# A change to a kernel

A Trainium2 kernel in raw Bass. Each change is traced through the code before it is run; then its result is given, and at the end why.

## The inputs

From the reference program:

~~~python
kernel_name = 'mk_gnn_resnorm_d1_gnn_r8_0db782'
_drawn_inputs = setup_inputs
def setup_inputs(seed: int=0):
    np.random.seed(seed)
    _w = jnp.asarray
    def _rec_inputs():
        import jax
        import jax.numpy as jnp
        _gk = jax.random.key(seed)
        x = -0.0001006 + 1 * jax.random.normal(jax.random.fold_in(_gk, 1), (6250, 96), jnp.float32)
        src = jax.random.randint(jax.random.fold_in(_gk, 2), (100000,), 0, 6250, jnp.int32)
        dst = jax.random.randint(jax.random.fold_in(_gk, 3), (100000,), 0, 6250, jnp.int32)
        _o = jnp.argsort(dst, stable=True)
        src = src[_o]
        dst = dst[_o]
        edge_attr_96 = 5.93493e-05 + 1.00006 * jax.random.normal(jax.random.fold_in(_gk, 11), (100000, 96), jnp.float32)
        return (x, src, dst, edge_attr_96)
    x, src, dst, edge_attr_96 = _rec_inputs()
    def _L0_gnn_setup():
        import jax, jax.numpy as jnp
        import numpy as np
        N_NODES = 6250
        N_EDGES = 100000
        IN_DIM = 96
        NUM_HEADS = 8
        HEAD_DIM = IN_DIM // NUM_HEADS
        key = jax.random.key(seed)
        ks = jax.random.split(key, 11)
        s = 1.0 / np.sqrt(IN_DIM)
        return {'x': jax.random.normal(ks[0], (N_NODES, IN_DIM), dtype=jnp.float32), 'edge_index': jax.random.randint(ks[1], (2, N_EDGES), 0, N_NODES, dtype=jnp.int64), 'edge_attr': jax.random.normal(ks[2], (N_EDGES, IN_DIM), dtype=jnp.float32), 'Wq': jax.random.normal(ks[3], (IN_DIM, IN_DIM), dtype=jnp.float32) * s, 'bq': jax.random.normal(ks[4], (IN_DIM,), dtype=jnp.float32) * s, 'Wk': jax.random.normal(ks[5], (IN_DIM, IN_DIM), dtype=jnp.float32) * s, 'bk': jax.random.normal(ks[6], (IN_DIM,), dtype=jnp.float32) * s, 'We': jax.random.normal(ks[7], (IN_DIM, IN_DIM), dtype=jnp.float32) * s, 'be': jax.random.normal(ks[8], (IN_DIM,), dtype=jnp.float32) * s, 'Wv': jax.random.normal(ks[9], (IN_DIM, IN_DIM), dtype=jnp.float32) * s, 'bv': jax.random.normal(ks[10], (IN_DIM,), dtype=jnp.float32) * s}
    _L0_gnn_all = _L0_gnn_setup()
    _L0_gnn_in = {k: v for k, v in _L0_gnn_all.items() if k in ('Wq', 'bq', 'Wk', 'bk', 'We', 'be', 'Wv', 'bv')}
    del _L0_gnn_all
    return {'x': x, 'src': src, 'dst': dst, 'edge_attr_96': edge_attr_96, 'L0_gnn_Wq': _L0_gnn_in['Wq'], 'L0_gnn_bq': _L0_gnn_in['bq'], 'L0_gnn_Wk': _L0_gnn_in['Wk'], 'L0_gnn_bk': _L0_gnn_in['bk'], 'L0_gnn_We': _L0_gnn_in['We'], 'L0_gnn_be': _L0_gnn_in['be'], 'L0_gnn_Wv': _L0_gnn_in['Wv'], 'L0_gnn_bv': _L0_gnn_in['bv']}
def setup_inputs(seed=0):
    import zlib
    import numpy as np
    out = dict(_drawn_inputs(seed))
    spreads = {}
    factors = {}
    for name, (base, spread) in spreads.items():
        noise = np.random.default_rng([zlib.crc32(name.encode()), seed]).standard_normal(out[name].shape)
        drawn = base * np.exp(spread * noise) if base else spread * noise
        out[name] = jnp.asarray(drawn.astype(out[name].dtype))
    for name, factor in factors.items():
        out[name] = (out[name] * factor).astype(out[name].dtype)
    return out
~~~

## The kernel

This version passes the check below. Parts that the changes do not touch are left out, as marked.

~~~python
import concourse.bass as bass
from concourse import mybir
from contextlib import ExitStack
P = 128
N = 6250
E = 100000
D = 96
H = 8
HD = D // H
DA = D + 1
T = 8
GE = T * P
NB = 96
TAIL_TILES = (8, 4, 2)
NG = NB + len(TAIL_TILES)
NW = -(-N // P)
NR = (NW + 1) * P
ML = D + H
EPS_Z = 1e-6
EPS_LN = 1e-5
U = 8
TURNS = NB // U
XG = 4
KV_CHUNKS = (4, 6, 10, 10, 8, 6, 4, 2)
Q_CHUNKS = (10, 10, 10, 10, 5, 5)
OT = NW
QB = 5
RB = 5
NX = NR + RB * P - P
ZT = 9
# ... lines 31 to 36 stand in the diff
def chunked(sizes):
# ... lines 38 to 44 stand in the diff
    q_table = nc.dram_tensor("q_table", (NR, 3 * D), bf16, kind="Internal").ap()
    rel_table = nc.dram_tensor("rel_table", (NG, GE), bf16, kind="Internal").ap()
    range_table = nc.dram_tensor("range_table", (NG, 2), f32, kind="Internal").ap()
    acc_table = nc.dram_tensor("acc_table", (NX, ML), f32, kind="Internal").ap()
    ctx = ExitStack()
    with ctx:
        def sb(name, shape, dt):
            return ctx.enter_context(nc.sbuf_tensor(name, shape, dt))
        def ps(name, shape, dt):
            return ctx.enter_context(nc.psum_tensor(name, shape, dt))
        sems = []
        def sem(name):
            sems.append(ctx.enter_context(nc.semaphore(name)))
            return sems[-1]
        wn = sb("wn", [DA, 3 * D], f32)
        we = sb("we", [DA, D], f32)
        xt = sb("xt", [P, NR], f32)
        kv = sb("kv", [P, U, T, 2 * D], f32)
        kv_stage = kv[:].rearrange("p s t f -> p (s t) f")[:, 0:NR // P]
        q_parts = sb("q_parts", [P, NR // P, 3, D], bf16)
        q_rest = sb("q_rest", [P, 2, QB, D], f32)
        zeros = sb("zeros", [P, ZT * ML], f32)
        xg = sb("xg", [P, XG, T, D], f32)
# ... lines 68 to 75 left out
        cut_int = sb("cut_int", [P, TURNS], i32)
        checks = sb("checks", [P, 16], f32)
        base_all = sb("base_all", [P, NG], f32)
        base_int = sb("base_int", [P, NG], i32)
        left_int = sb("left_int", [P, 1], i32)
        window = sb("window", [P, 1], f32)
        rel_group = sb("rel_group", [NG, GE], bf16)
# ... lines 83 to 88 stand in the diff
        qwin = sb("qwin", [P, 2, 3, D], bf16)
        pick = sb("pick", [P, 2, GE], bf16)
        place = sb("place", [P, 2, T1, P], f32)
        qk = sb("qk", [P, T, D], f32)
        qke = sb("qke", [P, T, D], f32)
        logit = sb("logit", [P, T * H], f32)
        clipped = sb("clipped", [P, 2, T * H], f32)
        msg = sb("msg", [P, 2, T, ML], f32)
        accs = sb("accs", [P, 4, ML], f32)
# ... lines 98 to 105 left out
        rz = sb("rz", [P, 2, 3, H], f32)
        yw = sb("yw", [P, 3, D], f32)
        outw = sb("outw", [P, 3, D], f32)
        bn = sb("bn", [P, 3, 6], f32)
        stat = sb("stat", [P, 3, 2], f32)
# ... lines 111 to 123 stand in the diff
        ids_made, ids_up, zero_set = sem("ids_made"), sem("ids_up"), sem("zero_set")
        kv_mm, kv_up, kv_out = sem("kv_mm"), sem("kv_up"), sem("kv_out")
        q_mm, q_hi, q_r, q_mid, q_up = sem("q_mm"), sem("q_hi"), sem("q_r"), sem("q_mid"), sem("q_up")
        q_out = sem("q_out")
        acc_zeroed = sem("acc_zeroed")
        range_up, range_out, range_in = sem("range_up"), sem("range_out"), sem("range_in")
        tables_chain, tables_up, rel_out = sem("tables_chain"), sem("tables_up"), sem("rel_out")
        idx_in = [sem(f"idx_in{i}") for i in range(U)]
        xg_in = [sem(f"xg_in{i}") for i in range(XG)]
        turned, turned_up, conv_mm, conv_up = sem("turned"), sem("turned_up"), sem("conv_mm"), sem("conv_up")
        kv_in = [sem(f"kv_in{i}") for i in range(U)]
        ea_in = [sem(f"ea_in{i}") for i in range(2)]
        rel_in = [sem(f"rel_in{i}") for i in range(4)]
        qwin_in = [sem(f"qwin_in{i}") for i in range(2)]
        evac_done, acc_out = sem("evac_done"), sem("acc_out")
        hb_in, xb_in, ob_out = sem("hb_in"), sem("xb_in"), sem("ob_out")
        batch_steps, squared, batch_root = sem("batch_steps"), sem("squared"), sem("batch_root")
        xlast_in, last_out, ob_free = sem("xlast_in"), sem("last_out"), sem("ob_free")
        e_done, q_done, sum_done = sem("e_done"), sem("q_done"), sem("sum_done")
        pick_done, place_done = sem("pick_done"), sem("place_done")
        qk_done, qke_done, logit_done = sem("qk_done"), sem("qke_done"), sem("logit_done")
        clip_done, msg_done = sem("clip_done"), sem("msg_done")
# ... lines 146 to 154 stand in the diff
            with eng.Fori(1, TURNS - 1) as r:
                for k in range(U):
                    body(r, k, U + k)
# ... lines 158 to 163 stand in the diff
            def load_idx(eng, g):
                eng.dma_start(idx[:, g % U], src[g]).then_inc(idx_in[g % U], 16)
            def load_ea(eng, r, k):
                eng.dma_start(ea[0:D, k % 2], eaT[bass.ds(U * r + k, 1)].rearrange("o d e -> (o d) e")
                              ).then_inc(ea_in[k % 2], 16)
            def load_windows(eng, r, k):
                base = eng.value_load(base_int[0:1, bass.ds(U * r + k, 1)], min_val=0, max_val=NR - P)
                eng.dma_start(qwin[:, k % 2].rearrange("p s d -> p (s d)"), q_table[bass.ds(base, P), :]
                              ).then_inc(qwin_in[k % 2], 16)
            with nc.Block() as block:
                @block.sync
                def _(sp):
                    if first:
                        sp.dma_start(wn[:], w_node).then_inc(w_in, 16)
                        for c, (tile, size) in enumerate(chunked(KV_CHUNKS)):
                            cols = slice(tile * P, (tile + size) * P)
                            sp.dma_start(xt[0:D, cols], xT[:, cols]).then_inc(xt_in[c], 16)
                            if c == 0:
                                sp.dma_start(xt[D:DA, :], ones).then_inc(ones_in, 16)
                            if c == 1:
                                sp.dma_start(dstg[:], dst_group).then_inc(dst_in, 16)
                                sp.dma_start(dstp[:], dst_tile).then_inc(dst_in, 16)
                        sp.dma_start(we[:], w_edge).then_inc(we_in, 16)
                        for s in range(2):
                            sp.dma_start(ea[D:DA, s], ones[:, 0:GE]).then_inc(we_in, 16)
                        for c, (tile, size) in enumerate(chunked(KV_CHUNKS)):
# ... lines 190 to 195 left out
                            if c == 2:
                                sp.wait_ge(range_out, 16)
                                sp.dma_start(ranges_all[:].rearrange("p g c -> p (g c)"),
                                             range_table.rearrange("g c -> (g c)").unsqueeze(0)
                                             .broadcast_to([P, NG * 2])).then_inc(range_in, 16)
# ... lines 201 to 208 left out
                    if first:
                        for c, (tile, size) in enumerate(chunked(Q_CHUNKS)):
# ... lines 211 to 213 left out
                            sp.dma_start(q_table[tile * P:(tile + size) * P, :].rearrange("(p t) f -> p t f", p=P),
                                         q_parts[:, tile:tile + size].rearrange("p t s d -> p t (s d)")
                                         ).then_inc(q_out, 16)
                        sp.wait_ge(q_out, 16 * len(Q_CHUNKS))
# ... lines 218 to 227 left out
                    def base_of(g):
                        return sp.value_load(base_int[0:1, bass.ds(g, 1)], min_val=0, max_val=NR - P)
                    def batch_out(r):
                        base = sp.value_load(cut_int[0:1, bass.ds(r - 1, 1)], min_val=0, max_val=NR - P)
                        sp.wait_ge(fin_done, r)
                        sp.dma_start(out[bass.ds(base, RB * P), :].rearrange("(p t) d -> p (t d)", p=P),
                                     ob[:].rearrange("p t d -> p (t d)")).then_inc(ob_out, 16)
                    def windows(r, k, at):
# ... lines 236 to 241 stand in the diff
                            sp.sem_inc(stores_begun, 1)
                        if first and k == CUT + 1:
                            sp.wait_ge(hb_in, 16 * (r + 1))
                            sp.sem_inc(stores_begun, 1)
                        sp.wait_ge(evac_done, g + 1)
                        sp.dma_start(acc_table[bass.ds(base, P), :], accs[:, k % 4]).then_inc(acc_out, 16)
                        if first and k == CUT + 1 and at >= U:
                            batch_out(r)
                            sp.wait_ge(ob_out, 16 * r)
                            sp.sem_inc(ob_free, 1)
                        if first and k == CUT:
                            base = sp.value_load(cut_int[0:1, bass.ds(r, 1)], min_val=0, max_val=NR - P)
                            if at >= U:
                                sp.wait_ge(batch_steps, BATCH_STEPS * r - BATCH_STEPS + 4)
                                sp.sem_inc(stores_begun, 1)
# ... lines 257 to 263 left out
                    if first:
                        sp.sem_inc(ob_free, 1)
                    engine_turns(sp, windows)
                    bases = [base_of(NB - 2), base_of(NB - 1), base_of(NB)]
                    if first:
                        for n in range(3):
                            sp.dma_start(xlast[:, n], xrows[bass.ds(bases[n], P), :]).then_inc(xlast_in, 16)
                        batch_out(TURNS)
                        sp.wait_ge(ob_out, 16 * TURNS)
                        for n in range(2):
# ... lines 274 to 276 left out
                            sp.dma_start(out[bass.ds(bases[n], P), :], outw[:, n]).then_inc(last_out, 16)
                        sp.wait_ge(last_out, 32)
                    sp.wait_ge(acc_out, 16 * NB)
                    if first:
                        sp.wait_ge(last_fin, 3)
                        sp.dma_start(out[bass.ds(bases[2], P), :], outw[:, 2]).then_inc(last_out, 16)
                    sp.wait_ge(evac_done, NB + 1)
                    sp.dma_start(acc_table[bass.ds(bases[2], P), :], accs[:, NB % 4]).then_inc(acc_out, 16)
                    sp.wait_ge(acc_out, 16 * (NB + 1))
                    if first:
                        sp.wait_ge(last_out, 48)
                @block.gpsimd
                def _(pool):
                    if first:
                        nc.gpsimd.iota(node_id[:], pattern=[[0, 1]], base=0, channel_multiplier=1,
# ... lines 292 to 297 stand in the diff
                        g = U * r + k
                        if at >= U:
                            pool.wait_ge(msg_done, g - U + 1)
                        if first and at == XG:
# ... lines 302 to 308 stand in the diff
                            else:
                                pool.indirect_dma_start(kv[:, k, t], None, kv_table, sources
                                                        ).then_inc(kv_in[k], 16)
                    engine_turns(pool, gathers)
# ... lines 313 to 318 stand in the diff
                            pool.wait_ge(xg_in[s], 16 * T)
                    nc.gpsimd.dma_reset()
                @block.tensor
                def _(pe):
                    if first:
                        pe.wait_ge(w_in, 16)
                        pe.wait_ge(ones_in, 16)
                        for c, (tile, size) in enumerate(chunked(KV_CHUNKS)):
                            pe.wait_ge(xt_in[c], 16)
                            nodes = xt[0:DA, tile * P:(tile + size) * P].rearrange("d (p t) -> d t p", t=size)
                            for t in range(0, size, 2):
# ... lines 330 to 332 left out
                                for j in range(2):
                                    last = nc.tensor.matmul(kv_banks[n % 4][:, j * 2 * D:(j + 1) * 2 * D],
                                                            nodes[:, t + j], wn[:, 0:2 * D],
                                                            start=True, stop=True)
                                last.then_inc(kv_mm, 1)
                        pe.wait_ge(kv_up, NR // P // 2)
                        for tile, size in chunked(Q_CHUNKS):
                            nodes = xt[0:DA, tile * P:(tile + size) * P].rearrange("d (p t) -> d t p", t=size)
                            for t in range(0, size, QB):
# ... lines 342 to 344 left out
                                for j in range(QB):
                                    last = nc.tensor.matmul(q_banks[n % 4][:, j * D:(j + 1) * D],
                                                            nodes[:, t + j], wn[:, 2 * D:3 * D],
                                                            start=True, stop=True)
                                last.then_inc(q_mm, 1)
                        pe.wait_ge(we_in, 48)
                        pe.wait_ge(q_r, NR // P // QB)
                    def to_edges_q(r, k, at):
# ... lines 353 to 357 left out
                        for t in range(tiles(at)):
                            for s in range(3):
                                last = nc.tensor.matmul(
# ... lines 361 to 363 left out
                        last.then_inc(q_done, 1)
                    def to_edges_e(r, k, at):
                        g = U * r + k
# ... lines 367 to 369 left out
                        for t in range(tiles(at)):
                            last = nc.tensor.matmul(
# ... lines 372 to 400 stand in the diff
                            pe.wait_ge(xg_in[n // 2], 16 * T)
                            if n >= 4:
                                pe.wait_ge(turned_up, n - 3)
                            for t in range(4):
                                last = nc.tensor.transpose(turn_banks[n % 4][0:D, t * P:(t + 1) * P],
                                                           xg[:, n // 2, 4 * (n % 2) + t], identity[:])
                            last.then_inc(turned, 1)
                        def convert(g):
                            turned_x = xt[0:DA, g * GE:(g + 1) * GE]
                            for b in range(T // 2):
# ... lines 411 to 415 left out
                                for j in range(2):
                                    last = nc.tensor.matmul(conv_banks[n % 2][:, j * 2 * D:(j + 1) * 2 * D],
                                                            turned_x[:, (2 * b + j) * P:(2 * b + j + 1) * P],
                                                            wn[:, 0:2 * D], start=True, stop=True)
                                last.then_inc(conv_mm, 1)
                        for g in range(XG - 1):
                            convert(g)
                        pe.wait_ge(turned_up, 2 * XG)
                    to_edges_e(0, 0, 0)
                    to_edges_q(0, 0, 0)
                    if first:
                        convert(XG - 1)
                        pe.wait_ge(conv_up, T // 2 * XG)
                    engine_turns(pe, products)
                @block.scalar
                def _(act):
                    for g in range(XG):
                        load_idx(act, g)
                    if first:
                        nc.scalar.preload_act_table_set("natural_log_exp_and_others")
                        for n in range(NR // P // 2):
                            if 8 <= n < 8 + U - XG:
# ... lines 438 to 446 left out
                    if first:
# ... lines 448 to 454 left out
                        for n in range(NR // P // QB):
# ... lines 456 to 458 left out
                            nc.scalar.activation(q_parts[:, n * QB:(n + 1) * QB, 1], q_rest[:, n % 2],
                                                 ACT.Copy).then_inc(q_mid, 1)
                    if first:
                        for n in range(2 * XG):
                            act.wait_ge(turned, n + 1)
                            nc.scalar.activation(xt[0:D, n * 4 * P:(n + 1) * 4 * P], turn_banks[n % 4][0:D, :],
                                                 ACT.Copy).then_inc(turned_up, 1)
                        for g in range(XG):
                            load_idx(act, U + g)
                        act.wait_ge(kv_out, 16 * len(KV_CHUNKS))
                        for n in range(T // 2 * XG):
                            act.wait_ge(conv_mm, n + 1)
                            nc.scalar.activation(
                                kv[:, 2 * n // T, 2 * n % T:2 * n % T + 2],
# ... lines 473 to 478 stand in the diff
                    def batch_rstd(r):
                        act.wait_ge(batch_steps, BATCH_STEPS * r - BATCH_STEPS + 9)
# ... lines 481 to 483 left out
                    def last_rstd(n, count):
# ... lines 485 to 487 left out
                        act.wait_ge(last_log, n + 1)
                        nc.scalar.activation(spread[:, 2, held], spread[:, 1, held], ACT.Exp, scale=-0.5
# ... lines 490 to 495 stand in the diff
                        if first and at == NB + 1:
                            last_rstd(0, 2)
                        if 1 <= at <= NB:
# ... lines 499 to 505 stand in the diff
                                batch_square(r)
                            if k == 4:
                                batch_rstd(r)
                        if at < NG:
# ... lines 510 to 512 left out
                            nt = tiles(at)
                            nc.scalar.activation(ps_wt[:, 0:nt * H], clipped[:, k % 2, 0:nt * H], ACT.Exp
                                                 ).then_inc(exp_done, 1)
                            if at >= 2:
                                act.wait_ge(sum_done, g - 1)
# ... lines 518 to 523 stand in the diff
                            load_ea(act, r, k + 2)
                            load_windows(act, r, k + 2)
# ... lines 526 to 537 stand in the diff
                    def link(ins):
                        chained[0] += 1
# ... lines 540 to 546 stand in the diff
                        nc.vector.memset(zeros[:], 0.0).then_inc(zero_set, 1)
                        dve.wait_ge(dst_in, 32)
                        nc.vector.tensor_reduce(ranges[:, 0:1], dstg[:], AX.X, ALU.min)
# ... lines 550 to 552 left out
                        nc.vector.tensor_tensor(ranges[:, 1:2], ranges[:, 2:3], ranges[:, 0:1],
                                                ALU.subtract).then_inc(range_up, 1)
# ... lines 555 to 604 left out
                    dve.sem_inc(tables_up, 1)
                    if first:
                        def remainder(n):
# ... lines 608 to 610 left out
                            nc.vector.scalar_tensor_tensor(
# ... lines 612 to 614 left out
                                op0=ALU.mult, op1=ALU.subtract).then_inc(q_r, 1)
                        remainder(0)
                        for n in range(NR // P // QB):
# ... lines 618 to 620 left out
                            nc.vector.tensor_tensor(q_parts[:, n * QB:(n + 1) * QB, 2], q_rest[:, n % 2],
                                                    q_parts[:, n * QB:(n + 1) * QB, 1],
                                                    ALU.subtract).then_inc(q_up, 1)
                    def make_pick(r, k, at):
# ... lines 625 to 628 left out
                        nc.vector.tensor_scalar(pick[:, k % 2], rel[:, k % 4], node_id[:], None,
                                                ALU.is_equal).then_inc(pick_done, 1)
                    def make_place(r, k, at):
                        g = U * r + k
                        np_ = T1 if at <= NB else tiles(at)
                        if at >= 2:
                            dve.wait_ge(sum_done, g - 1)
                        nc.vector.tensor_tensor(
# ... lines 637 to 642 stand in the diff
                        else:
                            dve.wait_ge(batch_steps, BATCH_STEPS * r - BATCH_STEPS + n)
                        yh = yb[:].rearrange("p t (h d) -> p t h d", h=H)
                        if n == 0:
                            ins = nc.vector.tensor_scalar(rzb[:, 0], hb[:, :, D:ML], EPS_Z, None, ALU.add)
# ... lines 648 to 680 left out
                        else:
# ... lines 682 to 684 left out
                            dve.sem_inc(batch_steps, 1)
# ... lines 686 to 690 left out
                    def last_moments(n, count, total):
                        held = slice(2 * n, 2 * n + count)
                        y = yw[:, held]
                        then_last(nc.vector.tensor_scalar(rz[:, 0, held], total[:, :, D:ML], EPS_Z, None, ALU.add))
                        then_last(nc.vector.reciprocal(rz[:, 1, held], rz[:, 0, held]))
                        then_last(nc.vector.tensor_tensor(
                            y.rearrange("p w (h d) -> p w h d", h=H),
                            total[:, :, 0:D].rearrange("p w (h d) -> p w h d", h=H),
                            rz[:, 1, held].unsqueeze(3).broadcast_to([P, count, H, HD]), ALU.mult))
                        dve.wait_ge(xlast_in, 48)
                        then_last(nc.vector.tensor_tensor(y, y, xlast[:, held], ALU.add))
                        for w in range(2 * n, 2 * n + count):
                            then_last(nc.vector.bn_stats(bn[:, w], yw[:, w]))
                        for w in range(2 * n, 2 * n + count):
                            then_last(nc.vector.bn_aggr(stat[:, w], bn[:, w]))
                        then_last(nc.vector.tensor_scalar(spread[:, 0, held], stat[:, held, 1], EPS_LN, None, ALU.add))
                        assert last_count[0] == LAST_SUMS[n]
                    def last_scale(n, count):
# ... lines 709 to 718 left out
                        for w in range(2 * n, 2 * n + count):
                            nc.vector.tensor_scalar(outw[:, w], yw[:, w], stat[:, w, 0:1], spread[:, 5, w:w + 1],
                                                    ALU.subtract, ALU.mult).then_inc(last_fin, 1)
                    def arithmetic(r, k, at):
# ... lines 723 to 726 left out
                        nt = tiles(at)
                        def between(place):
                            if not first or not U <= at < NB:
                                return
                            for n in BATCH_PLACES.get((k, place), ()):
                                batch_step(n, r)
# ... lines 733 to 738 stand in the diff
                        if first and at < XG:
# ... lines 740 to 746 stand in the diff
                            psQ[:, :, 0:nt // 2 * D].rearrange("p b (t d) -> p b t d", d=D),
                            kv[:, k, 0:nt, 0:D].rearrange("p (t b) d -> p b t d", **by_bank),
                            ALU.mult).then_inc(qk_done, 1)
# ... lines 750 to 762 left out
                        nc.vector.tensor_reduce(logit[:, 0:nt * H],
                                                qke[:, 0:nt].rearrange("p t (h d) -> p (t h) d", h=H), AX.X, ALU.add).then_inc(logit_done, 1)
# ... lines 765 to 777 left out
                        nc.vector.tensor_tensor(
                            msg[:, s, 0:nt, 0:D].rearrange("p t (h d) -> p t h d", h=H),
                            kv[:, k, 0:nt, D:2 * D].rearrange("p t (h d) -> p t h d", h=H),
                            ps_wt[:, 0:nt * H].rearrange("p (t h) -> p t h", t=nt).unsqueeze(3)
                            .broadcast_to([P, nt, H, HD]), ALU.mult).then_inc(msg_done, 1)
                        between(4)
# ... lines 784 to 789 stand in the diff
                        if first and at == NB:
                            dve.wait_ge(evac_done, NB)
                            last_moments(0, 2, accs[:, (NB - 2) % 4:(NB - 2) % 4 + 2])
                        if first and at == NB + 1:
                            last_scale(0, 2)
                    for g in range(2):
                        make_pick(0, g, g)
                    make_place(0, 0, 0)
# ... lines 798 to 804 stand in the diff
        def all_outputs():
            hsum = q_parts[:].rearrange("p t s d -> p (t s d)").bitcast(f32)[:, 0:OT * ML]
            hsum = hsum.rearrange("p (t f) -> p t f", t=OT)
            rows = kv[:].rearrange("p s t f -> p (s t f)")
            xr = rows[:, 0:OT * D].rearrange("p (t f) -> p t f", t=OT)
            y = xt[:, 0:OT * D].rearrange("p (t f) -> p t f", t=OT)
# ... lines 811 to 813 left out
            with nc.Block() as block:
                @block.sync
                def _(sp):
                    sp.dma_start(hsum, acc_table[0:NW * P, :].rearrange("(p t) f -> p t f", p=P)).then_inc(w_in, 16)
                    sp.dma_start(xr, xrows[0:NW * P, :].rearrange("(p t) f -> p t f", p=P)).then_inc(we_in, 16)
                    sp.wait_ge(fin_done, 1)
                    sp.dma_start(out[0:NW * P, :].rearrange("(p t) f -> p t f", p=P), y).then_inc(kv_out, 16)
# ... lines 821 to 828 left out
                def _(dve):
# ... lines 830 to 844 left out
                    nc.vector.tensor_tensor(y, y, st[:, 1].unsqueeze(2).broadcast_to([P, OT, D]),
                                            ALU.subtract).then_inc(log_done, 1)
# ... lines 847 to 863 left out
def kernel(x, src, dst, edge_attr_96, L0_gnn_Wq, L0_gnn_bq, L0_gnn_Wk, L0_gnn_bk, L0_gnn_We, L0_gnn_be,
# ... lines 865 to 868 left out
    x, src, dst, ea = (np.asarray(a) for a in (x, src, dst, edge_attr_96))
    wq, bq, wk, bk, we, be, wv, bv = (np.asarray(a) for a in (
        L0_gnn_Wq, L0_gnn_bq, L0_gnn_Wk, L0_gnn_bk, L0_gnn_We, L0_gnn_be, L0_gnn_Wv, L0_gnn_bv))
    xT = np.zeros((D, NR), x.dtype)
    xT[:, :N] = x.T
    xrows = np.zeros((NX, D), x.dtype)
    xrows[:N] = x
    src_pad = np.zeros((NG, GE), src.dtype)
# ... lines 877 to 879 left out
    for g in range(NG):
        held = min((TAIL_TILES[g - NB] if g >= NB else T) * P, E - first_edge)
        src_pad[g, :held] = src[first_edge:first_edge + held]
# ... lines 883 to 885 left out
    arrays = {
        "xT": xT,
# ... lines 888 to 893 stand in the diff
        "w_node": np.concatenate([np.concatenate([wk, wv, wq], 1), np.concatenate([bk, bv, bq])[None]], 0),
        "w_edge": np.concatenate([we, be[None]], 0),
# ... lines 896 to 903 left out
~~~

## The check

Each version is built for the chip and then run in the instruction-level simulator with its race detector on. The run must end, and the outputs must be finite and agree with the reference within bounds. A version can fail by a data race, a semaphore race, a deadlock, NaN or inf, wrong values, a read of memory that it has not written, or a refusal by the build. The simulator fills memory that was never written with NaN and refuses most reads of bytes that still belong to an earlier tile.

## Change 1, to the kernel above

~~~diff
--- before.py
+++ after.py
@@ -31,6 +31,11 @@
 T1 = T + 1
 BATCH_STEPS = 14
 CUT = 5
+PK, PT0 = 7, 4
+PE_EDGES = (T - PT0) * P
+OH = 12
+XP_CHUNKS = 5
+OH_SHARE = (9, 8, 8, 8, 8, 8)
 BATCH_PLACES = {(0, 2): (0,), (0, 4): (1,), (1, 0): (2,), (1, 4): (3,), (2, 0): (4,), (2, 2): (5,), (2, 4): (6,),
                 (3, 2): (7,), (3, 4): (8,), (4, 2): (9,), (4, 3): (10,), (4, 4): (11,), (4, 5): (12,), (5, 4): (13,)}
 LAST_SUMS = (9, 20)
@@ -38,7 +43,7 @@
     return [(sum(sizes[:c]), size) for c, size in enumerate(sizes)]
 def lap(r, k, ring):
     return (U // ring) * r + k // ring + 1
-def gnn_program(nc, xT, ones, xrows, src, dst_group, dst_tile, eaT, w_node, w_edge, out):
+def gnn_program(nc, xT, ones, xrows, src, src_group, dst_group, dst_tile, eaT, w_node, w_edge, out):
     f32, bf16, i32 = mybir.dt.float32, mybir.dt.bfloat16, mybir.dt.int32
     ALU, ACT, AX = mybir.AluOpType, mybir.ActivationFunctionType, mybir.AxisListType
     kv_table = nc.dram_tensor("kv_table", (NR, 2 * D), f32, kind="Internal").ap()
@@ -83,6 +88,12 @@
         rel_tile = sb("rel_tile", [P, NG * T1], bf16)
         node_id = sb("node_id", [P, 1], f32)
         node_row = sb("node_row", [P, P], f32)
+        src_wide = sb("src_wide", [P, PE_EDGES], i32)
+        src_short = sb("src_short", [P, PE_EDGES], mybir.dt.int16)
+        node_of = sb("node_of", [P, NW], f32)
+        onehot = xg[:].rearrange("p k t d -> p (k t d)").bitcast(bf16).rearrange("p (s e) -> p s e", e=PE_EDGES)
+        x_nodes = xt[:, 0:NW * D].rearrange("p (t d) -> p t d", d=D)
+        x_edges = xt[0:DA, NR - PE_EDGES:NR]
         idx = sb("idx", [P, U, T], i32)
         ea = sb("ea", [DA, 2, GE], f32)
         rel = sb("rel", [P, 4, GE], bf16)
@@ -111,13 +122,14 @@
         spread = sb("spread", [P, 6, 3], f32)
         psE = ps("psE", [P, 2, 512], f32)
         psQ = ps("psQ", [P, 2, 512], f32)
-        psA = ps("psA", [P, 2, 512], f32)
+        psA = ps("psA", [P, 512], f32)
+        ps_pick = ps("ps_pick", [P, 512], f32)
         psI = ps("psI", [P, 512], f32)
         psW = ps("psW", [P, 512], f32)
         ps_ids = psI[:, 0:P]
         ps_wt = psW[:, 0:T * H]
-        kv_banks = [psE[:, 0], psE[:, 1], psA[:, 0], psA[:, 1]]
-        turn_banks, conv_banks = [psE[:, 1], psA[:, 1], psQ[:, 0], psQ[:, 1]], [psA[:, 0], psW[:, :]]
+        kv_banks = [psE[:, 0], psE[:, 1], psA[:], ps_pick[:]]
+        turn_banks, conv_banks = [psE[:, 1], ps_pick[:], psQ[:, 0], psQ[:, 1]], [psA[:], psW[:, :]]
         q_banks = [psQ[:, 0], psQ[:, 1], psW[:, :], psE[:, 0]]
         w_in, we_in, dst_in, ones_in = sem("w_in"), sem("we_in"), sem("dst_in"), sem("ones_in")
         xt_in = [sem(f"xt_in{c}") for c in range(len(KV_CHUNKS))]
@@ -146,9 +158,14 @@
         exp_done, wt_done = sem("exp_done"), sem("wt_done")
         last_steps, last_log, last_root, last_fin = sem("last_steps"), sem("last_log"), sem("last_root"), sem("last_fin")
         log_done, fin_done = sem("log_done"), sem("fin_done")
+        x_in, x_hi, x_rest, x_mid, x_parts = sem("x_in"), sem("x_hi"), sem("x_rest"), sem("x_mid"), sem("x_parts")
+        src_in, src_cast, oh_made, oh_used = sem("src_in"), sem("src_cast"), sem("oh_made"), sem("oh_used")
+        picked_up, pconv_mm, pconv_up = sem("picked_up"), sem("pconv_mm"), sem("pconv_up")
         gathers_begun, stores_begun = sem("gathers_begun"), sem("stores_begun")
         def tiles(at):
             return TAIL_TILES[at - NB] if at >= NB else T
+        def onehots(k):
+            return range(sum(OH_SHARE[:k]), sum(OH_SHARE[:k + 1])) if k < len(OH_SHARE) else range(0)
         def engine_turns(eng, body):
             for k in range(U):
                 body(0, k, k)
@@ -158,6 +175,8 @@
             for at in range(NB - U, NG + 1):
                 body(at // U, at % U, at)
         def edge_pass(first):
+            def pooled(at):
+                return PT0 if first and U <= at < NB and at % U == PK else tiles(at)
             def load_rel(eng, r, k):
                 eng.dma_start(rel[:, k % 4], rel_table[bass.ds(U * r + k, 1), :].broadcast_to([P, GE])
                               ).then_inc(rel_in[k % 4], 16)
@@ -236,6 +255,16 @@
                         if at >= NB:
                             return
                         g = U * r + k
+                        if first and at == 0:
+                            sp.wait_ge(conv_mm, T // 2 * XG)
+                            sp.dma_start(x_nodes.rearrange("p t d -> p (t d)"),
+                                         xrows[0:NW * P, :].rearrange("(p t) d -> p (t d)", p=P)).then_inc(x_in, 16)
+                        if first and k == 3 and at + U < NB:
+                            if at >= U:
+                                sp.wait_ge(src_cast, r)
+                                sp.sem_inc(stores_begun, 1)
+                            sp.dma_start(src_wide[:], src_group[bass.ds(U * r + U + PK, 1), PT0 * P:GE]
+                                         .broadcast_to([P, PE_EDGES])).then_inc(src_in, 16)
                         base = base_of(g)
                         if at >= 1:
                             sp.wait_ge(acc_out, 16 * g)
@@ -292,6 +321,8 @@
                                        allow_small_or_imprecise_dtypes=True).then_inc(ids_made, 1)
                         nc.gpsimd.iota(node_row[:], pattern=[[1, P]], base=0, channel_multiplier=0,
                                        allow_small_or_imprecise_dtypes=True).then_inc(ids_made, 1)
+                        nc.gpsimd.iota(node_of[:], pattern=[[1, NW]], base=0, channel_multiplier=NW,
+                                       allow_small_or_imprecise_dtypes=True).then_inc(ids_made, 1)
                     def gathers(r, k, at):
                         if at >= NG:
                             return
@@ -302,7 +333,7 @@
                             pool.wait_ge(kv_out, 16 * len(KV_CHUNKS))
                         pool.wait_ge(idx_in[k], 16 * (r + 1))
                         pool.sem_inc(gathers_begun, 1)
-                        for t in range(tiles(at)):
+                        for t in range(pooled(at)):
                             sources = bass.IndirectOffsetOnAxis(ap=idx[:, k, t:t + 1], axis=0)
                             if first and at < XG:
                                 pool.indirect_dma_start(xg[:, k, t], None, xrows, sources).then_inc(xg_in[k], 16)
@@ -313,6 +344,8 @@
                     for s in range(U):
                         groups = len(range(s, NG, U)) - (1 if first and s < XG else 0)
                         missing = (T - TAIL_TILES[s]) if s < len(TAIL_TILES) else 0
+                        if first and s == PK:
+                            missing = (T - PT0) * (TURNS - 1)
                         pool.wait_ge(kv_in[s], 16 * (T * groups - missing))
                     if first:
                         for s in range(XG):
@@ -372,29 +405,56 @@
                                 psE[:, t % 2, t // 2 * D:(t // 2 + 1) * D],
                                 ea[:, k % 2, t * P:(t + 1) * P], we[:], start=True, stop=True)
                         last.then_inc(e_done, 1)
+                    def pick_nodes(r, k):
+                        if k == 0:
+                            pe.wait_ge(pconv_up, 2 * r - 1)
+                        for t in onehots(k):
+                            pe.wait_ge(oh_made, NW * r - NW + t + 1)
+                            for s in range(3):
+                                last = nc.tensor.matmul(ps_pick[0:D, 0:PE_EDGES], q_parts[:, t, s], onehot[:, t % OH],
+                                                        start=(t == 0 and s == 0), stop=(t == NW - 1 and s == 2))
+                            last.then_inc(oh_used, 1)
+                    def convert_picked(r, half):
+                        if half == 0:
+                            pe.wait_ge(picked_up, r)
+                        else:
+                            pe.wait_ge(pconv_up, 2 * r)
+                        for j in range(2):
+                            last = nc.tensor.matmul(ps_pick[:, j * 2 * D:(j + 1) * 2 * D],
+                                                    x_edges[:, (2 * half + j) * P:(2 * half + j + 1) * P],
+                                                    wn[:, 0:2 * D], start=True, stop=True)
+                        last.then_inc(pconv_mm, 1)
                     def products(r, k, at):
                         g = U * r + k
+                        picks = first and U <= at < NB
                         if at + 1 < NG:
+                            if picks and k == PK - 1:
+                                convert_picked(r, 0)
                             to_edges_q(r, k + 1, at + 1)
                             to_edges_e(r, k + 1, at + 1)
+                            if picks and k == PK - 1:
+                                convert_picked(r, 1)
+                            if picks and k < len(OH_SHARE):
+                                pick_nodes(r, k)
                         if at < NG:
                             s = k % 2
                             pe.wait_ge(place_done, g + 1)
                             pe.wait_ge(wt_done, g + 1)
-                            b = s if at < NB else NB % 2
-                            if 2 <= at <= NB:
-                                pe.wait_ge(evac_done, g - 1)
+                            if 1 <= at <= NB:
+                                pe.wait_ge(evac_done, g)
                             pe.wait_ge(msg_done, g + 1)
                             for t in range(tiles(at)):
                                 opens, closes = t == 0 and at <= NB, t == tiles(at) - 1
                                 closes = closes and (at == 0 or at == NG - 1)
-                                last = nc.tensor.matmul(psA[:, b, 0:ML], place[:, s, t], msg[:, s, t],
+                                last = nc.tensor.matmul(psA[:, 0:ML], place[:, s, t], msg[:, s, t],
                                                         start=opens, stop=closes)
                             if 1 <= at <= NB:
-                                pe.wait_ge(evac_done, g)
-                                last = nc.tensor.matmul(psA[:, b, 0:ML], place[:, s, T], accs[:, (k - 1) % 4],
+                                last = nc.tensor.matmul(psA[:, 0:ML], place[:, s, T], accs[:, (k - 1) % 4],
                                                         start=False, stop=(at < NB))
                             last.then_inc(sum_done, 1)
+                        if first and at == U - 1:
+                            pe.wait_ge(x_parts, XP_CHUNKS)
+                            pe.sem_inc(oh_used, 1)
                     if first:
                         pe.wait_ge(ids_up, 2)
                         for n in range(2 * XG):
@@ -473,6 +533,24 @@
                                 conv_banks[n % 2][:, 0:4 * D].rearrange("p (j f) -> p j f", j=2), ACT.Copy
                             ).then_inc(conv_up, 1)
                         act.wait_ge(conv_up, T // 2 * XG)
+                    def x_chunk(tensor, c):
+                        each = -(-NW // XP_CHUNKS)
+                        return tensor[:, c * each:min(c * each + each, NW)]
+                    def leading_x(c):
+                        if c == 0:
+                            act.wait_ge(q_out, 16 * len(Q_CHUNKS))
+                            act.wait_ge(x_in, 16)
+                        nc.scalar.activation(x_chunk(q_parts, c)[:, :, 0], x_chunk(x_nodes, c), ACT.Copy
+                                             ).then_inc(x_hi, 1)
+                    def middle_x(c):
+                        act.wait_ge(x_rest, c + 1)
+                        nc.scalar.activation(x_chunk(q_parts, c)[:, :, 1], x_chunk(x_nodes, c), ACT.Copy
+                                             ).then_inc(x_mid, 1)
+                    def keep_picked(r, half):
+                        act.wait_ge(pconv_mm, 2 * r - 1 + half)
+                        nc.scalar.activation(
+                            kv[:, PK, PT0 + 2 * half:PT0 + 2 * half + 2],
+                            ps_pick[:, 0:4 * D].rearrange("p (j f) -> p j f", j=2), ACT.Copy).then_inc(pconv_up, 1)
                     def batch_square(r):
                         act.wait_ge(batch_steps, BATCH_STEPS * r - BATCH_STEPS + 7)
                         nc.scalar.activation(y2[:], yb[:], ACT.Square).then_inc(squared, 1)
@@ -490,6 +568,13 @@
                                              ).then_inc(last_root, 1)
                     def weights(r, k, at):
                         g = U * r + k
+                        if first and 2 <= at < 2 + XP_CHUNKS:
+                            leading_x(at - 2)
+                        if first and 3 <= at < 3 + XP_CHUNKS:
+                            middle_x(at - 3)
+                        if first and U <= at < NB and k == PK - 1:
+                            act.wait_ge(oh_used, NW * r + 1)
+                            nc.scalar.activation(x_edges[0:D], ps_pick[0:D, 0:PE_EDGES], ACT.Copy).then_inc(picked_up, 1)
                         if first and at == NB:
                             batch_square(r)
                             batch_rstd(r)
@@ -499,7 +584,7 @@
                             if at >= 5:
                                 act.wait_ge(acc_out, 16 * (g - 4))
                             act.wait_ge(sum_done, g)
-                            nc.scalar.activation(accs[:, (k - 1) % 4], psA[:, (k - 1) % 2, 0:ML], ACT.Copy
+                            nc.scalar.activation(accs[:, (k - 1) % 4], psA[:, 0:ML], ACT.Copy
                                                  ).then_inc(evac_done, 1)
                         if first and U <= at < NB:
                             if k == 3:
@@ -518,6 +603,9 @@
                             nc.scalar.activation(msg[:, k % 2, 0:nt, D:ML],
                                                  clipped[:, k % 2, 0:nt * H].rearrange("p (t h) -> p t h", t=nt),
                                                  ACT.Exp).then_inc(wt_done, 1)
+                            if first and U <= at < NB and k == PK - 1:
+                                keep_picked(r, 0)
+                                keep_picked(r, 1)
                         if at + 3 < NG:
                             load_rel(act, r, k + 3)
                         if at + 2 < NG:
@@ -526,12 +614,13 @@
                         if at + U < NG and not (first and at < XG):
                             act.dma_start(idx[:, k], src[bass.ds(g + U, 1)].rearrange("o p t -> (o p) t")
                                           ).then_inc(idx_in[k], 16)
+                    act.sem_inc(pconv_up, 1)
                     engine_turns(act, weights)
                     if first:
                         last_rstd(1, 1)
                     act.wait_ge(acc_out, 16 * (NB - 3))
                     act.wait_ge(sum_done, NG)
-                    nc.scalar.activation(accs[:, NB % 4], psA[:, NB % 2, 0:ML], ACT.Copy).then_inc(evac_done, 1)
+                    nc.scalar.activation(accs[:, NB % 4], psA[:, 0:ML], ACT.Copy).then_inc(evac_done, 1)
                 @block.vector
                 def _(dve):
                     chained = [0]
@@ -540,7 +629,7 @@
                         ins.then_inc(tables_chain, 1)
                         dve.wait_ge(tables_chain, chained[0])
                     if first:
-                        dve.wait_ge(ids_made, 2)
+                        dve.wait_ge(ids_made, 3)
                         nc.vector.tensor_copy(ps_ids, node_row[:]).then_inc(ids_up, 1)
                         nc.vector.tensor_scalar(identity[:], node_row[:], node_id[:], None, ALU.is_equal
                                                 ).then_inc(ids_up, 1)
@@ -637,6 +726,28 @@
                             place[:, k % 2, 0:np_], ps_ids.unsqueeze(1).broadcast_to([P, np_, P]),
                             rel_tile[:, bass.ds(g * T1, np_)].unsqueeze(2).broadcast_to([P, np_, P]),
                             ALU.is_equal).then_inc(place_done, 1)
+                    def x_chunk(tensor, c):
+                        each = -(-NW // XP_CHUNKS)
+                        return tensor[:, c * each:min(c * each + each, NW)]
+                    def rest_x(c):
+                        dve.wait_ge(x_hi, c + 1)
+                        nc.vector.tensor_tensor(x_chunk(x_nodes, c), x_chunk(x_nodes, c), x_chunk(q_parts, c)[:, :, 0],
+                                                ALU.subtract).then_inc(x_rest, 1)
+                    def last_x(c):
+                        dve.wait_ge(x_mid, c + 1)
+                        nc.vector.tensor_tensor(x_chunk(q_parts, c)[:, :, 2], x_chunk(x_nodes, c),
+                                                x_chunk(q_parts, c)[:, :, 1], ALU.subtract).then_inc(x_parts, 1)
+                    def make_onehots(r, k):
+                        if k == 0:
+                            dve.wait_ge(oh_used, NW * r - NW + 1)
+                            dve.wait_ge(src_in, 16 * r)
+                            nc.vector.tensor_copy(src_short[:], src_wide[:]).then_inc(src_cast, 1)
+                            dve.wait_ge(src_cast, r)
+                        for t in onehots(k):
+                            if t >= OH:
+                                dve.wait_ge(oh_used, NW * r - NW + t - OH + 2)
+                            nc.vector.tensor_scalar(onehot[:, t % OH], src_short[:], node_of[:, t:t + 1], None,
+                                                    ALU.is_equal).then_inc(oh_made, 1)
                     def batch_step(n, r):
                         if n == 0:
                             dve.wait_ge(hb_in, 16 * r)
@@ -733,6 +844,8 @@
                         if first and at == NB:
                             for n in range(7, BATCH_STEPS):
                                 batch_step(n, r)
+                        if first and U <= at < NB and k < len(OH_SHARE):
+                            make_onehots(r, k)
                         dve.wait_ge(q_done, g + 1)
                         if at >= 1:
                             dve.wait_ge(qke_done, g)
@@ -740,7 +853,11 @@
                             dve.wait_ge(conv_up, T // 2 * (k + 1))
                         else:
                             fills = r if first and k < XG else r + 1
-                            dve.wait_ge(kv_in[k], 16 * (T * fills - (T - nt)))
+                            if first and k == PK and at >= U:
+                                dve.wait_ge(kv_in[k], 16 * (PT0 * r + T))
+                                dve.wait_ge(pconv_up, 2 * r + 1)
+                            else:
+                                dve.wait_ge(kv_in[k], 16 * (T * fills - (T - nt)))
                         by_bank = dict(b=2, t=nt // 2)
                         nc.vector.tensor_tensor(
                             qk[:, 0:nt].rearrange("p (t b) d -> p b t d", **by_bank),
@@ -784,6 +901,10 @@
                         if at + 2 < NG:
                             make_pick(r, k + 2, at + 2)
                         between(5)
+                        if first and 3 <= at < 3 + XP_CHUNKS:
+                            last_x(at - 3)
+                        if first and 2 <= at < 2 + XP_CHUNKS:
+                            rest_x(at - 2)
                         if first and at == NB - 1:
                             for n in range(7):
                                 batch_step(n, r + 1)
@@ -798,7 +919,7 @@
                     engine_turns(dve, arithmetic)
                     if first:
                         dve.wait_ge(sum_done, NG)
-                        last_moments(1, 1, psA[:, NB % 2:NB % 2 + 1, 0:ML])
+                        last_moments(1, 1, psA[:, 0:ML].unsqueeze(1))
                         last_scale(1, 1)
         def next_pass():
             nc.all_engine_barrier(sems_to_clear=range(sems[0].num, sems[-1].num + 1))
@@ -888,6 +1009,7 @@
         "ones": np.ones((1, NR), x.dtype),
         "xrows": xrows,
         "src": np.ascontiguousarray(src_pad.reshape(NG, T, P).transpose(0, 2, 1)),
+        "src_group": src_pad,
         "dst_group": dst_pad,
         "dst_tile": np.ascontiguousarray(dst_pad.reshape(NG * T, P).T),
         "eaT": np.ascontiguousarray(ea_pad.transpose(0, 2, 1)),
~~~

### Trace

1. Hunks in order.
 - Constants: `PK=7, PT0=4`, `PE_EDGES=512`, `OH=12`, `XP_CHUNKS=5`, `OH_SHARE` (9+8·5=49=NW).
 - Signature gains `src_group`.
 - SBUF: `src_wide`, `src_short`, `node_of`; views `onehot` over `xg`, `x_nodes` and `x_edges` over `xt`.
 - PSUM: `psA` becomes one bank; the other becomes `ps_pick`; bank lists are renamed.
 - Twelve semaphores, `onehots`, `pooled`.
 - SP: load of `x_nodes`, loads of `src_wide`.
 - Pool: third iota, fewer gathers for group 7 of a turn, final count changed.
 - PE: `pick_nodes`, `convert_picked`, an earlier `evac_done` wait, a `sem_inc` on `oh_used`.
 - ACT: x splitting, `picked_up`, `keep_picked`, initial `pconv_up`, single-bank evacuation.
 - DVE: `ids_made` 3, splitting, `make_onehots`, new kv wait, `last_moments` view.
 - Host: `"src_group": src_pad`.

2. Shapes. NW=49, NR=6400. `xg` has 4·8·96=3072 fp32, hence 6144 bf16 = 12·512, which matches OH. `x_nodes` is `xt` columns 0..4703, `x_edges` columns 5888..6399; they are disjoint. Row 96 of `xt` holds ones. The x load overwrites that row only up to column 4703, and the turned x only used rows 0..95, columns 0..4095. `x_edges[0:D]` leaves row 96 alone, so the bias row survives for `convert_picked`. Named SBUF growth is 2048+1024+196 bytes; several buffers are left out, so no total can be formed. PSUM: 2+2+1+1+1+1 = 8 banks, unchanged.

3. Can the x load overtake readers of `xt`? `sp.wait_ge(conv_mm, T // 2 * XG)` waits for 16, the whole conversion. The Trainium skill's tensor engine page says that MATMULs complete in program order, so earlier kv and q products are done too. ACT's writes to `xt` preceded the conversions. No cycle follows: `convert(3)` runs before PE's turns, needs ACT's `conv_up`, and ACT needs `kv_out`, which SP issued earlier. Closed for the printed users of `xt`; lines 68-75 and 98-105 are left out and could hold other views.

4. Splitting. ACT's `leading_x(0)` waits `q_out` full and `x_in` 16 before writing `q_parts`. Chunks are 10,10,10,10,9. For chunk c: ACT at=2+c makes `x_hi`; DVE at the end of at=2+c waits `x_hi` c+1 and subtracts in place; ACT at=3+c waits `x_rest` c+1; DVE at the end of at=3+c waits `x_mid` c+1. The read by `last_x` of what `rest_x` wrote on the same engine is ordered through `x_mid`, which follows `x_rest`. ACT in weights(3) waits on the end of DVE arithmetic(2), which needs only weights(2) and earlier. Last: `x_parts` 5 arrives at the end of arithmetic(7); PE waits for it after the sums of at=7. Arithmetic(7) uses q and e products made in products(6), so no cycle. Three bf16 parts of 8 bits carry a fp32 mantissa, so values stay accurate.

5. One-hot indices. `node_of` is 49p+t from the iota (`channel_multiplier=NW`), and `"(p t) d -> p (t d)"` puts node 49p+t at [p,t]. DVE waits `ids_made` 3. Node numbers stay below 6250, so int16 is exact. `src` tile t, partition p is `src_pad[g, t*128+p]`; the loaded columns 512..1023 are tiles 4..7. `convert_picked` takes columns (2·half+j)·128 and `keep_picked` writes tiles 4+2·half+j. These agree. The argument order in `arrays` matches the signature; the calling lines are left out.

6. Source loads. SP at k=3 loads row 8r+15 for turn r+1, for r=0..10; at=91 is excluded. Last row 95. DVE waits `src_in` 16r; the next load waits `src_cast` r, so two loads never share the count in flight. `src_short` is overwritten only after `oh_used` 49(r-1)+1, meaning all its former comparisons completed. `dve.wait_ge(src_cast, r)` covers the same-engine read. Closed.

7. One-hot ring. PE's initial increment makes `oh_used` 1. At r=1, t=0..8 waits 1; t=12 waits 2, that is, the use of t=0; t=48 waits 38, the use of t=36. For r=6, t=12 waits 247 = 1+245+1. At r=11 the total ends at 540 = 49·11+1. In time: k=1 makes t=9..16, needing uses to t=4, and `pick_nodes(r,0)` covers t≤8. k=2 needs t≤12, covered to 16; k=5 needs t≤36, covered to 40. PE's `pick_nodes(k)` comes after edge products that need arithmetic(8r+k), which makes the one-hots first. No cycle. The initial write over `xg` follows transposes that completed long before.

8. `ps_pick`. `pconv_up` starts at 1. Pick r waits 2r-1; ACT reads after `oh_used` 49r+1, sets `picked_up` r; half 0 waits that; ACT keeps it after `pconv_mm` 2r-1, making `pconv_up` 2r; half 1 waits 2r; ACT keeps after 2r, making 2r+1; next pick waits 2(r+1)-1. r=1: 1, 2, 3; r=11: 21, 22, 23. Writes by PE and reads by ACT never overlap in the bank. The Trainium skill's PSUM page says such an overlap raises PSUM_COLLISION; here every handover is waited for. The accumulation clears at t=0, s=0 only, and the out is 512 fp32, one bank.

9. Does half 1 deadlock? PE in products(8r+6) waits ACT `keep_picked(r,0)`, after weights(8r+6). That needs clipping from arithmetic(8r+6), whose q and e products came in products(8r+5); its next-place work needs only `sum_done` 8r+6, also from products(8r+5). ACT's half 1 then waits PE's half 1, which waits for half 0. DVE arithmetic(8r+7) then waits `pconv_up` 2r+1. Closed.

10. kv slot 7. Turn 0 gathers 8 tiles, turns 1..11 gather 4. DVE waits 16(4r+8): 192 at r=1, 832 at r=11. Pool ends at 16(96-44)=832. ACT overwrites tiles 4..7 in weights(8r+6), after `clip_done` of a group later than the last `msg` read of group 8r-1. Gathers write tiles 0..3 only. `x_edges` is rewritten after the former turn's `pconv_mm`. Closed.

11. Single `psA`. Products(g) now waits `evac_done` g before `start=True`; ACT evacuates after `sum_done` g, at weights(g). Group 96 waits `evac_done` 96; 97 and 98 extend the same sum. ACT's evacuation needs nothing from products(g). The final DVE read `psA[:, 0:ML].unsqueeze(1)` is [P,1,104], and ACT's final copy stands behind `last_rstd(1, 1)`, whose `last_log` wait belongs to the chain after DVE's moments. The later pass is unaffected: `pooled` and the new blocks test `first`, and the new semaphores lie inside the cleared range.

12. Legality. `tensor_scalar` has one int16 input and a fp32 pointer scalar, bf16 output; the PE pick has bf16 on both sides; PSUM is touched by PE, ACT and DVE only. The riskiest access is ACT's write to kv tiles 4..7 together with reuse of `ps_pick`; `dve.wait_ge(pconv_up, 2 * r + 1)` and `pe.wait_ge(pconv_up, 2 * r - 1)` close it. What remains is unprinted aliasing of `xt` or `q_parts` and the SBUF total. The forecast is a pass.

Verdict before the run: it passes the check (chance of passing: 83 in 100).

### Result

The version passed the check. It also gave the right result on a Trainium2 chip.

## Why change 1 passed

A near version failed with a data race:

~~~text
PsumBankConflict: PSUM bank conflict (core 0): Activation WRITE(psI) and the earlier DVE READ(psI) both use PSUM bank 6, partitions 0-31, and nothing orders them: the earlier instruction is DVE instruction #63 and engine Activation is only synchronized with DVE instructions through #62.
Prior Instruction I-4806 : DVE TensorTensor out=[dt.float32@place_set+1152:[[2304, 128], [1, 1152]]] in=[dt.float32@psI_set:[[512, 128], [0, 9], [1, 128]], dt.bfloat16@rel_tile_set+9:[[891, 128], [1, 9], [0, 128]]] op=AluOpType.is_equal  update:S[place_done]++1
[cut]
~~~

From that version to this one (the hunks that bear on the fault; 9 others are left out):

~~~diff
--- before.py
+++ after.py
@@ -123,11 +123,12 @@
         psE = ps("psE", [P, 2, 512], f32)
         psQ = ps("psQ", [P, 2, 512], f32)
-        psA = ps("psA", [P, 2, 512], f32)
+        psA = ps("psA", [P, 512], f32)
+        ps_pick = ps("ps_pick", [P, 512], f32)
         psI = ps("psI", [P, 512], f32)
         psW = ps("psW", [P, 512], f32)
         ps_ids = psI[:, 0:P]
-        ps_wt = psI[:, P:P + T * H]
-        kv_banks = [psE[:, 0], psE[:, 1], psA[:, 0], psA[:, 1]]
-        turn_banks, conv_banks = [psE[:, 1], psA[:, 1], psQ[:, 0], psQ[:, 1]], [psA[:, 0], psW[:, :]]
+        ps_wt = psW[:, 0:T * H]
+        kv_banks = [psE[:, 0], psE[:, 1], psA[:], ps_pick[:]]
+        turn_banks, conv_banks = [psE[:, 1], ps_pick[:], psQ[:, 0], psQ[:, 1]], [psA[:], psW[:, :]]
         q_banks = [psQ[:, 0], psQ[:, 1], psW[:, :], psE[:, 0]]
         w_in, we_in, dst_in, ones_in = sem("w_in"), sem("we_in"), sem("dst_in"), sem("ones_in")
@@ -411,9 +412,7 @@
                             pe.wait_ge(oh_made, NW * r - NW + t + 1)
                             for s in range(3):
-                                last = nc.tensor.matmul(psW[0:D, 0:PE_EDGES], q_parts[:, t, s], onehot[:, t % OH],
+                                last = nc.tensor.matmul(ps_pick[0:D, 0:PE_EDGES], q_parts[:, t, s], onehot[:, t % OH],
                                                         start=(t == 0 and s == 0), stop=(t == NW - 1 and s == 2))
                             last.then_inc(oh_used, 1)
-                        if k == len(OH_SHARE) - 1:
-                            pe.sem_inc(picked, 1)
                     def convert_picked(r, half):
                         if half == 0:
@@ -422,5 +421,5 @@
                             pe.wait_ge(pconv_up, 2 * r)
                         for j in range(2):
-                            last = nc.tensor.matmul(psW[:, j * 2 * D:(j + 1) * 2 * D],
+                            last = nc.tensor.matmul(ps_pick[:, j * 2 * D:(j + 1) * 2 * D],
                                                     x_edges[:, (2 * half + j) * P:(2 * half + j + 1) * P],
                                                     wn[:, 0:2 * D], start=True, stop=True)
@@ -442,18 +441,19 @@
                             pe.wait_ge(place_done, g + 1)
                             pe.wait_ge(wt_done, g + 1)
-                            b = s if at < NB else NB % 2
-                            if 2 <= at <= NB:
-                                pe.wait_ge(evac_done, g - 1)
+                            if 1 <= at <= NB:
+                                pe.wait_ge(evac_done, g)
                             pe.wait_ge(msg_done, g + 1)
                             for t in range(tiles(at)):
                                 opens, closes = t == 0 and at <= NB, t == tiles(at) - 1
                                 closes = closes and (at == 0 or at == NG - 1)
-                                last = nc.tensor.matmul(psA[:, b, 0:ML], place[:, s, t], msg[:, s, t],
+                                last = nc.tensor.matmul(psA[:, 0:ML], place[:, s, t], msg[:, s, t],
                                                         start=opens, stop=closes)
                             if 1 <= at <= NB:
-                                pe.wait_ge(evac_done, g)
-                                last = nc.tensor.matmul(psA[:, b, 0:ML], place[:, s, T], accs[:, (k - 1) % 4],
+                                last = nc.tensor.matmul(psA[:, 0:ML], place[:, s, T], accs[:, (k - 1) % 4],
                                                         start=False, stop=(at < NB))
                             last.then_inc(sum_done, 1)
+                        if first and at == U - 1:
+                            pe.wait_ge(x_parts, XP_CHUNKS)
+                            pe.sem_inc(oh_used, 1)
                     if first:
                         pe.wait_ge(ids_up, 2)
@@ -553,5 +551,5 @@
                         nc.scalar.activation(
                             kv[:, PK, PT0 + 2 * half:PT0 + 2 * half + 2],
-                            psW[:, 0:4 * D].rearrange("p (j f) -> p j f", j=2), ACT.Copy).then_inc(pconv_up, 1)
+                            ps_pick[:, 0:4 * D].rearrange("p (j f) -> p j f", j=2), ACT.Copy).then_inc(pconv_up, 1)
                     def batch_square(r):
                         act.wait_ge(batch_steps, BATCH_STEPS * r - BATCH_STEPS + 7)
@@ -576,6 +574,6 @@
                             middle_x(at - 3)
                         if first and U <= at < NB and k == PK - 1:
-                            act.wait_ge(picked, r)
-                            nc.scalar.activation(x_edges[0:D], psW[0:D, 0:PE_EDGES], ACT.Copy).then_inc(picked_up, 1)
+                            act.wait_ge(oh_used, NW * r + 1)
+                            nc.scalar.activation(x_edges[0:D], ps_pick[0:D, 0:PE_EDGES], ACT.Copy).then_inc(picked_up, 1)
                         if first and at == NB:
                             batch_square(r)
@@ -587,5 +585,5 @@
                                 act.wait_ge(acc_out, 16 * (g - 4))
                             act.wait_ge(sum_done, g)
-                            nc.scalar.activation(accs[:, (k - 1) % 4], psA[:, (k - 1) % 2, 0:ML], ACT.Copy
+                            nc.scalar.activation(accs[:, (k - 1) % 4], psA[:, 0:ML], ACT.Copy
                                                  ).then_inc(evac_done, 1)
                         if first and U <= at < NB:
~~~

The easiest place to break is the PSUM bank assignment. Picking source nodes needs an accumulator, and all eight banks were taken. This version reduces `psA` to one bank and gives the other to `ps_pick`. `ps_wt = psW[:, 0:T * H]` therefore stays where it was, and in the printed lines only DVE touches `psI`.

The near version accumulated the picks in `psW` and had `ps_wt = psI[:, P:P + T * H]`. ACT's exponential then wrote the bank that `make_place` reads as `ps_ids`. The named DVE instruction reads `psI` columns 0..127, with rel_tile offset 9 and nine tiles, so it is `make_place` for group 1. The ACT instruction is not printed; likely it is the `ps_wt` exponential. The columns differ but the bank is shared. The message says ACT was synchronized only through DVE #62, and the read is #63.

The deciding rule is in the Trainium skill's PSUM page and the message: two engines must be ordered by bank and quadrant, not by address.

The single `psA` bank is safe because `pe.wait_ge(evac_done, g)` now precedes the opening matmul. `ps_pick` passes between PE and ACT through `oh_used`, `picked_up`, `pconv_mm` and `pconv_up`.

The trace in hindsight. The forecast was right. Step 8 decided it, with step 11: every handover of `ps_pick` and `psA` is waited for, and 1, 2, 3 at r=1 and 21, 22, 23 at r=11 recount. Two details are false. Step 11 says that the later pass is unaffected because the new blocks test `first`, but `act.sem_inc(pconv_up, 1)` and the single-bank `psA` lines do not test it, so the later pass runs them too; the increment is harmless there, since the printed waits on `pconv_up` are reached only when `first` holds, and the same `evac_done` waits guard `psA`. Step 2 says that the turned x only used rows 0..95, but `turned_x = xt[0:DA, g * GE:(g + 1) * GE]` also reads row 96, the ones; the `conv_mm` wait of step 3 covers that read. The trace did not examine `ps_wt` beside `ps_ids`, the pair at risk in the near version; here the `ps_wt` line is unchanged. Steps 7, 10 and 11 rest partly on left-out waits, such as those around `clipped` and `last_log`. The result settles the open doubts of steps 2, 3 and 12 about the SBUF total and unseen views of `xt` and `q_parts`. The chip result was right as well.

To carry over. When a change needs a PSUM accumulator and all banks are taken, list every engine that touches each bank, at any column, and check that a wait orders each cross-engine pair. Moving a small buffer into free columns of another engine's bank creates such a pair.
